# Rework of the prologue: interleaved split of the contraction axis, one 32-partition copy of the condition weights, grouped adapter loads, reordered weight preparation and a tensor-engine warm-up

A Trainium2 kernel in raw Bass, reviewed for correctness before it was run.

## The reference

~~~python
import numpy as np
import jax
import jax.numpy as jnp
def _softmax(x, axis=-1):
    return jax.nn.softmax(x, axis=axis)
def _gelu(x):
    return jax.nn.gelu(x, approximate=True)
def _silu(x):
    return jax.nn.silu(x)
def _sigmoid(x):
    return jax.nn.sigmoid(x)
def _layernorm(x, axis=-1, eps=1e-05):
    m = jnp.mean(x, axis=axis, keepdims=True)
    v = jnp.var(x, axis=axis, keepdims=True)
    return (x - m) / jnp.sqrt(v + eps)
def _scatter_add(tgt, idx, src, axis=0):
    return tgt.at[idx].add(src)
def _segment_sum(src, seg, n):
    return jax.ops.segment_sum(src, seg, n)
kernel_name = 'mk_cond_resid_d2_seqx_r8_648957'
def setup_inputs(seed: int=0):
    np.random.seed(seed)
    _w = jnp.asarray
    def _rec_inputs():
        import jax
        import jax.numpy as jnp
        _rk = jax.random.key(seed)
        x = -7.109e-05 + 0.9999 * jax.random.normal(jax.random.fold_in(_rk, 1), (64, 32, 512), jnp.float32)
        _lenS = 32 - jax.random.randint(jax.random.fold_in(_rk, 7), (64,), 0, max(1, 32 // 4) + 1, jnp.int32)
        _lenS2 = 32 - jax.random.randint(jax.random.fold_in(_rk, 8), (64,), 0, max(1, 32 // 4) + 1, jnp.int32)
        itok_B_0_15 = jax.random.randint(jax.random.fold_in(_rk, 11), (64,), 0, 16, jnp.int32)
        itok_B_0_23 = jax.random.randint(jax.random.fold_in(_rk, 12), (64,), 0, 24, jnp.int32)
        return (x, itok_B_0_15, itok_B_0_23)
    x, itok_B_0_15, itok_B_0_23 = _rec_inputs()
    def _L0_cond_setup():
        import jax, jax.numpy as jnp
        import numpy as np
        B, C, T = (64, 32, 512)
        S, D = (16, 32)
        key = jax.random.key(seed)
        k1, k2, k3 = jax.random.split(key, 3)
        x = jax.random.normal(k1, (B, C, T), dtype=jnp.float32)
        condition = jax.random.randint(k2, (B,), 0, S, dtype=jnp.int64)
        bound = float(np.sqrt(6.0 / C))
        weights = jax.random.uniform(k3, (S, C, D), dtype=jnp.float32, minval=-bound, maxval=bound)
        return {'x': x, 'condition': condition, 'weights': weights}
    _L0_cond_all = _L0_cond_setup()
    _L0_cond_in = {k: v for k, v in _L0_cond_all.items() if k in ('weights',)}
    del _L0_cond_all
    def _L1_cond_setup():
        import jax, jax.numpy as jnp
        import numpy as np
        R = 16
        ALPHA = 32
        SCALING = ALPHA / R
        SLOTS = 32
        IN_F = 512
        OUT_F = 512
        B, T = (8, 128)
        key = jax.random.key(seed)
        k1, k2, k3, k4, k5, k6 = jax.random.split(key, 6)
        x = jax.random.normal(k1, (B, T, IN_F), dtype=jnp.float32)
        adapter_mapping = jax.random.randint(k2, (B,), 0, SLOTS, dtype=jnp.int32)
        W = jax.random.normal(k3, (OUT_F, IN_F), dtype=jnp.float32) * 0.02
        b = jax.random.normal(k4, (OUT_F,), dtype=jnp.float32) * 0.02
        lora_As = jax.random.normal(k5, (SLOTS, IN_F, R), dtype=jnp.float32) * 0.02
        lora_Bs = jax.random.normal(k6, (SLOTS, R, OUT_F), dtype=jnp.float32) * 0.02
        return {'x': x, 'adapter_mapping': adapter_mapping, 'W': W, 'b': b, 'lora_As': lora_As, 'lora_Bs': lora_Bs}
    _L1_cond_all = _L1_cond_setup()
    _L1_cond_in = {k: v for k, v in _L1_cond_all.items() if k in ('W', 'b', 'lora_As', 'lora_Bs')}
    del _L1_cond_all
    return {'x': x, 'itok_B_0_15': itok_B_0_15, 'itok_B_0_23': itok_B_0_23, 'L0_cond_weights': _L0_cond_in['weights'], 'L1_cond_W': _L1_cond_in['W'], 'L1_cond_b': _L1_cond_in['b'], 'L1_cond_lora_As': _L1_cond_in['lora_As'], 'L1_cond_lora_Bs': _L1_cond_in['lora_Bs']}
def reference(x, itok_B_0_15, itok_B_0_23, L0_cond_weights, L1_cond_W, L1_cond_b, L1_cond_lora_As, L1_cond_lora_Bs):
    import jax
    import jax.numpy as jnp
    def _L0_cond_ref(x, condition, weights):
        import jax, jax.numpy as jnp
        import numpy as np
        B, C, T = (64, 32, 512)
        S, D = (16, 32)
        W = weights[condition]
        return jnp.einsum('bct,bcd->bdt', x, W)
    def _L1_cond_ref(x, adapter_mapping, W, b, lora_As, lora_Bs):
        import jax, jax.numpy as jnp
        import numpy as np
        R = 16
        ALPHA = 32
        SCALING = ALPHA / R
        SLOTS = 32
        IN_F = 512
        OUT_F = 512
        B, T = (8, 128)
        base_out = jnp.einsum('bti,oi->bto', x, W) + b
        A = lora_As[adapter_mapping]
        Bm = lora_Bs[adapter_mapping]
        lora_h = jnp.einsum('bti,bir->btr', x, A)
        lora_out = jnp.einsum('btr,bro->bto', lora_h, Bm)
        return base_out + lora_out * SCALING
    x = x + _L0_cond_ref(x, itok_B_0_15, L0_cond_weights)
    x = x + _L1_cond_ref(x, itok_B_0_23, L1_cond_W, L1_cond_b, L1_cond_lora_As, L1_cond_lora_Bs)
    return x
_drawn_inputs = setup_inputs
def setup_inputs(seed=0):
    import zlib
    import numpy as np
    out = dict(_drawn_inputs(seed))
    spreads = {}
    factors = {'L1_cond_b': 5.712}
    for name, (base, spread) in spreads.items():
        noise = np.random.default_rng([zlib.crc32(name.encode()), seed]).standard_normal(out[name].shape)
        drawn = base * np.exp(spread * noise) if base else spread * noise
        out[name] = jnp.asarray(drawn.astype(out[name].dtype))
    for name, factor in factors.items():
        out[name] = (out[name] * factor).astype(out[name].dtype)
    return out
~~~

## The kernel before

This version passed the check below.

~~~python
from contextlib import ExitStack
import concourse.bass as bass
from concourse import mybir
F32 = mybir.dt.float32
F32R = mybir.dt.float32r
I32 = mybir.dt.int32
U32 = mybir.dt.uint32
ALU = mybir.AluOpType
AX_X = mybir.AxisListType.X
P = 128
ALPHA = 32
def lora_residual_program(nc, x, cond, adapter, w0, w, bias, lora_a, lora_b, out):
    B, C, T = x.shape
    S0 = w0.shape[0]
    SLOTS, _, R = lora_a.shape
    O = w.shape[0]
    SCALING = float(ALPHA // R)
    J = P // C
    TILES = B // J
    KC = T // P
    HALF = O // 2
    HJ = J // 2
    AC = HJ * R
    NW = AC + HALF
    WROW = AC + HALF + AC
    A_AT = (0, AC + HALF)
    MOV = (0, AC)
    H_PS = (0, HALF)
    Y_PS = (AC, 0)
    assert C == 32 and 2 * R == 32 and J == 4 and O == T == 512 and TILES % 2 == 0
    x_rows = x.rearrange("b c t -> (b c) t")
    out_rows = out.rearrange("b c t -> (b c) t")
    with ExitStack() as ctx:
        def sb(name, shape, dt):
            return ctx.enter_context(nc.sbuf_tensor(name, shape, dt))
        def sem(name):
            return ctx.enter_context(nc.semaphore(name))
        ident = sb("ident", [P, P], F32)
        own_mask = sb("own_mask", [P, P], F32)
        pick = sb("pick", [P, J], F32)
        part = sb("part", [P, 1], I32)
        r_int = sb("r_int", [P, 1], I32)
        r_of_p = sb("r_of_p", [P, 1], F32)
        eye32 = sb("eye32", [P, C], F32)
        cond_sb = sb("cond_sb", [1, B], I32)
        ad_sb = sb("ad_sb", [P, B], I32)
        ad_pick = sb("ad_pick", [P, TILES, J], F32)
        ad_row = sb("ad_row", [P, TILES], F32)
        b_index = sb("b_index", [P, TILES], U32)
        b_index_slot = [sb(f"b_index_slot{s}", [P, 1], U32) for s in range(2)]
        w0_all = sb("w0_all", [P, S0, C], F32)
        m_blocks = [sb(f"m_blocks{s}", [P, P], F32) for s in range(2)]
        w_nat = sb("w_nat", [P, KC, T], F32)
        wa = sb("wa", [P, KC, 2, 2, WROW], F32R)
        a_raw = sb("a_raw", [P, SLOTS * KC, R], F32)
        a_split = sb("a_split", [P, SLOTS * KC, 2, R], F32R)
        bias_sb = sb("bias_sb", [P, O], F32)
        b_raw = [sb(f"b_raw{s}", [P, O], F32) for s in range(2)]
        b_hi = [sb(f"b_hi{s}", [P, O], F32R) for s in range(2)]
        b_lo = [sb(f"b_lo{s}", [P, O], F32R) for s in range(2)]
        x_sb = [sb(f"x_sb{s}", [P, T], F32) for s in range(2)]
        x1_hi = [sb(f"x1_hi{s}", [P, T], F32R) for s in range(2)]
        x1_lo = [sb(f"x1_lo{s}", [P, T], F32R) for s in range(2)]
        h_split = [sb(f"h_split{s}", [P, J, 2, R], F32R) for s in range(2)]
        ht_sb = [sb(f"ht_sb{s}", [P, P], F32R) for s in range(2)]
        y_sb = [sb(f"y_sb{s}", [P, O], F32) for s in range(2)]
        y_ps = [ctx.enter_context(nc.psum_tensor(f"y_ps{s}", [P, 2, 512], F32)) for s in range(2)]
        x1_ps = [ctx.enter_context(nc.psum_tensor(f"x1_ps{s}", [P, T], F32)) for s in range(2)]
        ht_ps = [ctx.enter_context(nc.psum_tensor(f"ht_ps{s}", [P, 512], F32)) for s in range(2)]
        cond_loaded = sem("cond_loaded")
        ad_loaded = sem("ad_loaded")
        w0_loaded = sem("w0_loaded")
        w_loaded = [sem(f"w_loaded{c}") for c in range(KC)]
        a_loaded = sem("a_loaded")
        bias_loaded = sem("bias_loaded")
        x_loaded = [sem(f"x_loaded{s}") for s in range(2)]
        b_gathered = [sem(f"b_gathered{s}") for s in range(2)]
        y_stored = [sem(f"y_stored{s}") for s in range(2)]
        ident_zero = sem("ident_zero")
        ident_ready = sem("ident_ready")
        part_ready = sem("part_ready")
        m_zero = sem("m_zero")
        dve_chain = sem("dve_chain")
        w0_ready = sem("w0_ready")
        w_plus_i = sem("w_plus_i")
        wt_ps_ready = sem("wt_ps_ready")
        w_hi_ready = sem("w_hi_ready")
        w_ready = sem("w_ready")
        a_hi_ready = sem("a_hi_ready")
        a_split_ready = sem("a_split_ready")
        b_index_ready = sem("b_index_ready")
        b_index_copied = sem("b_index_copied")
        m_ready = sem("m_ready")
        a_ready = sem("a_ready")
        b_hi_ready = sem("b_hi_ready")
        b_ready = sem("b_ready")
        x1_computed = sem("x1_computed")
        x1_hi_ready = sem("x1_hi_ready")
        x1_ready = sem("x1_ready")
        main_done = sem("main_done")
        h_hi_ready = sem("h_hi_ready")
        h_ready = sem("h_ready")
        ht_computed = sem("ht_computed")
        ht_ready = sem("ht_ready")
        lora_done = sem("lora_done")
        y_ready = sem("y_ready")
        block = ctx.enter_context(nc.Block())
        @block.sync
        def _(sp):
            sp.dma_start(cond_sb[:, :], cond.rearrange("(a b) -> a b", a=1)).then_inc(cond_loaded, 16)
            for j in range(J):
                sp.dma_start(w0_all[j * C:(j + 1) * C, :, :], w0.rearrange("s c d -> c s d")).then_inc(w0_loaded, 16)
            def load_x(u, s):
                sp.dma_start(x_sb[s][:, :], x_rows[bass.ds(u * P, P), :]).then_inc(x_loaded[s], 16)
            def store_y(u, s):
                sp.wait_ge(y_ready, u + 1)
                sp.dma_start(out_rows[bass.ds(u * P, P), :], y_sb[s][:, :]).then_inc(y_stored[s], 16)
            load_x(0, 0)
            load_x(1, 1)
            sp.dma_start(a_raw[:, :, :], lora_a.rearrange("s (k p) r -> p (s k) r", p=P)).then_inc(a_loaded, 16)
            sp.dma_start(bias_sb[:, :], bias.rearrange("(a o) -> a o", a=1).broadcast_to([P, O])).then_inc(bias_loaded, 16)
            sp.wait_ge(x1_computed, 1)
            load_x(2, 0)
            sp.wait_ge(x1_computed, 2)
            load_x(3, 1)
            with sp.Fori(0, TILES // 2 - 2) as i:
                for s in range(2):
                    u = 2 * i + s
                    store_y(u, s)
                    sp.wait_ge(x1_computed, u + 3)
                    load_x(u + 4, s)
            for u in range(TILES - 4, TILES):
                store_y(u, u % 2)
            for s in range(2):
                sp.wait_ge(y_stored[s], 16 * (TILES // 2))
        @block.gpsimd
        def _(pool):
            pool.memset(ident[:, :], 0.0).then_inc(ident_zero, 1)
            pool.wait_ge(ident_zero, 1)
            pool.affine_select(out=ident[:, :], in_=ident[:, :], compare_op=ALU.not_equal, fill=1.0,
                               base=0, pattern=[[-1, P]], channel_multiplier=1).then_inc(ident_ready, 1)
            pool.iota(part[:, :], pattern=[[0, 1]], base=0, channel_multiplier=1).then_inc(part_ready, 1)
            adapters = [pool.alloc_register(f"adapter{j}") for j in range(J)]
            def take_index(u, s, first=False):
                if not first:
                    pool.wait_ge(b_ready, u - 1)
                pool.tensor_copy(b_index_slot[s][:, :], b_index[:, bass.ds(u, 1)]).then_inc(b_index_copied, 1)
            def place_a(u, s, first=False):
                pool.load(adapters, ad_sb[0:1, bass.ds(u * J, J)])
                if not first:
                    pool.wait_ge(main_done, u - 1)
                    pool.wait_ge(b_index_copied, u + 1)
                for j in range(J):
                    slot = pool.snap(adapters[j], min_val=0, max_val=SLOTS - 1)
                    at = A_AT[s] + (j % HJ) * R
                    last = pool.tensor_copy(
                        wa[:, :, :, j // HJ, at:at + R],
                        a_split[:, bass.ds(slot * KC, KC), :, :])
                last.then_inc(a_ready, 1)
            def gather_b(s):
                pool.indirect_dma_start(
                    b_raw[s][:, :], None, lora_b.rearrange("s r o -> (s r) o"),
                    bass.IndirectOffsetOnAxis(ap=b_index_slot[s][:, 0:1], axis=0)).then_inc(b_gathered[s], 16)
            pool.wait_ge(b_index_ready, 1)
            take_index(0, 0, first=True)
            take_index(1, 1, first=True)
            pool.wait_ge(b_index_copied, 2)
            gather_b(0)
            gather_b(1)
            pool.wait_ge(a_split_ready, 1)
            place_a(0, 0, first=True)
            place_a(1, 1, first=True)
            with pool.Fori(1, TILES // 2) as i:
                for s in range(2):
                    u = 2 * i + s
                    take_index(u, s)
                    place_a(u, s)
                    gather_b(s)
        @block.scalar
        def _(act):
            act.dma_start(ad_sb[:, :], adapter.rearrange("(a b) -> a b", a=1).broadcast_to([P, B])).then_inc(ad_loaded, 16)
            for k in range(KC):
                act.dma_start(w_nat[:, k, :], w[k * P:(k + 1) * P, :]).then_inc(w_loaded[k], 16)
            conds = [act.alloc_register(f"cond{j}") for j in range(J)]
            def build_m(u, s, first=False):
                act.load(conds, cond_sb[0:1, bass.ds(u * J, J)])
                if not first:
                    act.wait_ge(x1_computed, u - 1)
                for j in range(J):
                    slot = act.snap(conds[j], min_val=0, max_val=S0 - 1)
                    q = slice(j * C, (j + 1) * C)
                    last = act.copy(m_blocks[s][q, j * C:(j + 1) * C], w0_all[q, bass.ds(slot, 1), :])
                last.then_inc(m_ready, 1)
            def round_x1(u, s, first=False):
                act.wait_ge(x1_computed, u + 1)
                if not first:
                    act.wait_ge(main_done, u - 1)
                act.copy(x1_hi[s][:, :], x1_ps[s][:, :]).then_inc(x1_hi_ready, 1)
            def round_b(u, s, n, first=False):
                act.wait_ge(b_gathered[s], 16 * (n + 1))
                if not first:
                    act.wait_ge(lora_done, u - 1)
                act.copy(b_hi[s][:, :], b_raw[s][:, :]).then_inc(b_hi_ready, 1)
            def round_h(u, s, first=False):
                act.wait_ge(main_done, u + 1)
                if not first:
                    act.wait_ge(ht_computed, u - 1)
                act.copy(h_split[s][:, :, 0, :].rearrange("p (a j) r -> p a j r", a=2),
                         y_ps[s][:, :, H_PS[s]:H_PS[s] + AC].rearrange("p a (j r) -> p a j r", j=HJ)
                         ).then_inc(h_hi_ready, 1)
            act.wait_ge(cond_loaded, 16)
            act.wait_ge(w0_ready, 1)
            act.wait_ge(m_zero, 2)
            build_m(0, 0, first=True)
            build_m(1, 1, first=True)
            for k in range(KC):
                act.wait_ge(wt_ps_ready, k + 1)
                act.copy(wa[:, k, 0, :, AC:AC + HALF],
                         y_ps[k // 2][:, k % 2, :].rearrange("p (a o) -> p a o", a=2)).then_inc(w_hi_ready, 1)
            round_x1(0, 0, first=True)
            act.wait_ge(a_loaded, 16)
            act.copy(a_split[:, :, 0, :], a_raw[:, :, :]).then_inc(a_hi_ready, 1)
            round_x1(1, 1, first=True)
            build_m(2, 0)
            round_b(0, 0, 0, first=True)
            def step(u, s, n, first=False, more_x=True, more_m=True):
                round_h(u - 1, 1 - s, first=first)
                if more_x:
                    round_x1(u + 1, 1 - s)
                if more_m:
                    build_m(u + 2, s)
                round_b(u, s, n, first=first)
            step(1, 1, 0, first=True)
            step(2, 0, 1, first=True)
            with act.Fori(1, TILES // 2 - 2) as i:
                step(2 * i + 1, 1, i)
                step(2 * i + 2, 0, i + 1)
            step(TILES - 3, 1, TILES // 2 - 2)
            step(TILES - 2, 0, TILES // 2 - 1, more_m=False)
            step(TILES - 1, 1, TILES // 2 - 1, more_x=False, more_m=False)
            round_h(TILES - 1, 1)
        @block.vector
        def _(dve):
            chained = [0]
            def link(ins):
                chained[0] += 1
                ins.then_inc(dve_chain, 1)
                dve.wait_ge(dve_chain, chained[0])
            for s in range(2):
                nc.vector.memset(m_blocks[s][:, :], 0.0).then_inc(m_zero, 1)
            nc.vector.memset(pick[:, :], 0.0)
            link(nc.vector.memset(own_mask[:, :], 0.0))
            for j in range(J):
                q = slice(j * C, (j + 1) * C)
                nc.vector.memset(own_mask[q, q], SCALING)
                last = nc.vector.memset(pick[q, j:j + 1], float(R))
            link(last)
            dve.wait_ge(part_ready, 1)
            link(nc.vector.tensor_single_scalar(r_int[:, :], part[:, :], R - 1, ALU.bitwise_and))
            link(nc.vector.tensor_copy(r_of_p[:, :], r_int[:, :]))
            dve.wait_ge(ad_loaded, 16)
            link(nc.vector.tensor_tensor(ad_pick[:, :, :], ad_sb[:, :].rearrange("p (u j) -> p u j", j=J),
                                         pick[:, :].rearrange("p (a j) -> p a j", a=1).broadcast_to([P, TILES, J]), ALU.mult))
            link(nc.vector.reduce_sum(ad_row[:, :], ad_pick[:, :, :], AX_X))
            nc.vector.tensor_scalar(b_index[:, :], ad_row[:, :], r_of_p[:, 0:1], None,
                                    ALU.add).then_inc(b_index_ready, 1)
            dve.wait_ge(ident_ready, 1)
            for j in range(J):
                q = slice(j * C, (j + 1) * C)
                last = nc.vector.tensor_copy(eye32[q, :], ident[q, q])
            link(last)
            dve.wait_ge(w0_loaded, 16 * J)
            nc.vector.tensor_tensor(w0_all[:, :, :], w0_all[:, :, :],
                                    eye32[:, :].rearrange("p (a d) -> p a d", a=1).broadcast_to([P, S0, C]),
                                    ALU.add).then_inc(w0_ready, 1)
            for k in range(KC):
                dve.wait_ge(w_loaded[k], 16)
                nc.vector.tensor_tensor(w_nat[:, k, k * P:(k + 1) * P], w_nat[:, k, k * P:(k + 1) * P],
                                        ident[:, :], ALU.add).then_inc(w_plus_i, 1)
            for k in range(KC):
                dve.wait_ge(w_hi_ready, k + 1)
                nc.vector.tensor_tensor(wa[:, k, 1, :, AC:AC + HALF],
                                        y_ps[k // 2][:, k % 2, :].rearrange("p (a o) -> p a o", a=2),
                                        wa[:, k, 0, :, AC:AC + HALF], ALU.subtract).then_inc(w_ready, 1)
            def rest_x1(u, s):
                dve.wait_ge(x1_hi_ready, u + 1)
                nc.vector.tensor_tensor(x1_lo[s][:, :], x1_ps[s][:, :], x1_hi[s][:, :],
                                        ALU.subtract).then_inc(x1_ready, 1)
            def rest_b(u, s):
                dve.wait_ge(b_hi_ready, u + 1)
                nc.vector.tensor_tensor(b_lo[s][:, :], b_raw[s][:, :], b_hi[s][:, :],
                                        ALU.subtract).then_inc(b_ready, 1)
            def rest_h(u, s):
                dve.wait_ge(h_hi_ready, u + 1)
                nc.vector.tensor_tensor(
                    h_split[s][:, :, 1, :].rearrange("p (a j) r -> p a j r", a=2),
                    y_ps[s][:, :, H_PS[s]:H_PS[s] + AC].rearrange("p a (j r) -> p a j r", j=HJ),
                    h_split[s][:, :, 0, :].rearrange("p (a j) r -> p a j r", a=2),
                    ALU.subtract).then_inc(h_ready, 1)
            def mask_ht(u, s, first=False):
                dve.wait_ge(ht_computed, u + 1)
                if not first:
                    dve.wait_ge(lora_done, u - 1)
                nc.vector.tensor_tensor(ht_sb[s][:, :], ht_ps[s][:, 0:P], own_mask[:, :],
                                        ALU.mult).then_inc(ht_ready, 1)
            def finish_y(u, s, n, first=False):
                dve.wait_ge(lora_done, u + 1)
                if not first:
                    dve.wait_ge(y_stored[s], 16 * n)
                nc.vector.tensor_tensor(
                    y_sb[s][:, :].rearrange("p (a o) -> p a o", a=2),
                    y_ps[s][:, :, Y_PS[s]:Y_PS[s] + HALF],
                    bias_sb[:, :].rearrange("p (a o) -> p a o", a=2), ALU.add).then_inc(y_ready, 1)
            rest_x1(0, 0)
            dve.wait_ge(a_hi_ready, 1)
            nc.vector.tensor_tensor(a_split[:, :, 1, :], a_raw[:, :, :], a_split[:, :, 0, :],
                                    ALU.subtract).then_inc(a_split_ready, 1)
            rest_x1(1, 1)
            rest_b(0, 0)
            dve.wait_ge(bias_loaded, 16)
            def step(u, s, n, first=False, more_x=True):
                rest_h(u - 1, 1 - s)
                mask_ht(u - 1, 1 - s, first=first)
                if more_x:
                    rest_x1(u + 1, 1 - s)
                rest_b(u, s)
                finish_y(u - 1, 1 - s, n, first=first)
            step(1, 1, 0, first=True)
            step(2, 0, 0, first=True)
            with dve.Fori(1, TILES // 2 - 1) as i:
                step(2 * i + 1, 1, i)
                step(2 * i + 2, 0, i)
            step(TILES - 1, 1, TILES // 2 - 1, more_x=False)
            rest_h(TILES - 1, 1)
            mask_ht(TILES - 1, 1)
            finish_y(TILES - 1, 1, TILES // 2 - 1)
        @block.tensor
        def _(pe):
            def x1_of(u, s, n, first=False):
                pe.wait_ge(x_loaded[s], 16 * (n + 1))
                pe.wait_ge(m_ready, u + 1)
                if not first:
                    pe.wait_ge(x1_ready, u - 1)
                for k in range(KC):
                    last = nc.tensor.matmul(x1_ps[s][:, k * P:(k + 1) * P], x_sb[s][:, k * P:(k + 1) * P],
                                            m_blocks[s][:, :], start=True, stop=True)
                last.then_inc(x1_computed, 1)
            def main_chunk(s, k):
                for half in range(2):
                    for lo_x, lo_w in ((0, 0), (0, 1), (1, 0)):
                        last = nc.tensor.matmul(
                            y_ps[s][:, half, 0:NW], (x1_lo if lo_x else x1_hi)[s][:, k * P:(k + 1) * P],
                            wa[:, k, lo_w, half, MOV[s]:MOV[s] + NW],
                            start=(k == 0 and not lo_x and not lo_w), stop=(k == KC - 1 and lo_x == 1),
                            skip_group_check=True)
                return last
            def main_first(u, s, first=False):
                pe.wait_ge(x1_ready, u + 1)
                pe.wait_ge(a_ready, u + 1)
                if not first:
                    pe.wait_ge(y_ready, u - 1)
                main_chunk(s, 0)
            def transpose_h(u, s):
                pe.wait_ge(h_ready, u + 1)
                nc.tensor.transpose(ht_ps[s][:, 0:P], h_split[s][:, :, :, :].rearrange("p j e r -> p (j e r)").bitcast(F32),
                                    ident[:, :]).then_inc(ht_computed, 1)
            def lora(u, s):
                pe.wait_ge(ht_ready, u + 1)
                pe.wait_ge(b_ready, u + 1)
                for half in range(2):
                    for b_part in (b_hi, b_lo):
                        last = nc.tensor.matmul(
                            y_ps[s][:, half, Y_PS[s]:Y_PS[s] + HALF], ht_sb[s][:, :],
                            b_part[s][:, half * HALF:(half + 1) * HALF], start=False, stop=True,
                            skip_group_check=True)
                last.then_inc(lora_done, 1)
            pe.wait_ge(w_plus_i, KC)
            for k in range(KC):
                for ok in range(KC):
                    last = nc.tensor.transpose(y_ps[k // 2][:, k % 2, ok * P:(ok + 1) * P],
                                               w_nat[:, ok, k * P:(k + 1) * P], ident[:, :])
                last.then_inc(wt_ps_ready, 1)
            x1_of(0, 0, 0, first=True)
            x1_of(1, 1, 0, first=True)
            pe.wait_ge(w_ready, KC)
            main_first(0, 0, first=True)
            for k in range(1, KC):
                last = main_chunk(0, k)
            last.then_inc(main_done, 1)
            x1_of(2, 0, 1)
            def step(u, s, n_x=None, first=False):
                main_first(u, s, first=first)
                transpose_h(u - 1, 1 - s)
                main_chunk(s, 1)
                main_chunk(s, 2)
                lora(u - 1, 1 - s)
                main_chunk(s, 3).then_inc(main_done, 1)
                if n_x is not None:
                    x1_of(u + 2, s, n_x)
            step(1, 1, 1, first=True)
            step(2, 0, 2)
            with pe.Fori(1, TILES // 2 - 2) as i:
                step(2 * i + 1, 1, i + 1)
                step(2 * i + 2, 0, i + 2)
            step(TILES - 3, 1, TILES // 2 - 1)
            step(TILES - 2, 0)
            step(TILES - 1, 1)
            transpose_h(TILES - 1, 1)
            lora(TILES - 1, 1)
_INS = ["x", "itok_B_0_15", "itok_B_0_23", "L0_cond_weights", "L1_cond_W", "L1_cond_b",
        "L1_cond_lora_As", "L1_cond_lora_Bs"]
def kernel(**inputs):
    import numpy as _np
    import concourse.bacc as _bacc
    from concourse import mybir as _mybir
    from concourse.bass_utils import run_bass_kernel_spmd as _run
    nc = _bacc.Bacc("TRN2", target_bir_lowering=False, num_devices=1)
    arrays, args = {}, []
    for name in _INS:
        a = _np.ascontiguousarray(inputs[name])
        arrays[f"in_{name}"] = a
        args.append(nc.dram_tensor(f"in_{name}", a.shape, _mybir.dt.from_np(a.dtype), kind="ExternalInput").ap())
    shape = inputs["x"].shape
    args.append(nc.dram_tensor("out", shape, _mybir.dt.float32, kind="ExternalOutput").ap())
    lora_residual_program(nc, *args)
    r = _run(nc, [arrays], core_ids=[0])
    return r.results[0]["out"]
~~~

## The change

The change shortens the time before the first tile. The contraction axis is split as `t = m*256 + 2*p + e`, so that each adapter-A descriptor carries two adjacent rows, and the A tensor and W are loaded in pieces whose processing starts as each piece lands. The condition weights are loaded once on 32 partitions instead of four times, and the scalar engine copies them into the diagonal blocks. The tensor engine runs a few matmuls on a zeroed block while the loads are in flight, so that its clock is up when real work begins.

~~~diff
--- before.py
+++ after.py
@@ -17,8 +17,12 @@
     SCALING = float(ALPHA // R)
     J = P // C
     TILES = B // J
     KC = T // P
+    KM = KC // 2
+    TM = T // KM
+    A_GROUPS = 4
+    WARM_UP = 14
     HALF = O // 2
     HJ = J // 2
     AC = HJ * R
     NW = AC + HALF
@@ -40,16 +44,15 @@
         pick = sb("pick", [P, J], F32)
         part = sb("part", [P, 1], I32)
         r_int = sb("r_int", [P, 1], I32)
         r_of_p = sb("r_of_p", [P, 1], F32)
-        eye32 = sb("eye32", [P, C], F32)
         cond_sb = sb("cond_sb", [1, B], I32)
         ad_sb = sb("ad_sb", [P, B], I32)
         ad_pick = sb("ad_pick", [P, TILES, J], F32)
         ad_row = sb("ad_row", [P, TILES], F32)
         b_index = sb("b_index", [P, TILES], U32)
         b_index_slot = [sb(f"b_index_slot{s}", [P, 1], U32) for s in range(2)]
-        w0_all = sb("w0_all", [P, S0, C], F32)
+        w0_all = sb("w0_all", [C, S0, C], F32)
         m_blocks = [sb(f"m_blocks{s}", [P, P], F32) for s in range(2)]
         w_nat = sb("w_nat", [P, KC, T], F32)
         wa = sb("wa", [P, KC, 2, 2, WROW], F32R)
         a_raw = sb("a_raw", [P, SLOTS * KC, R], F32)
@@ -69,10 +72,10 @@
         ht_ps = [ctx.enter_context(nc.psum_tensor(f"ht_ps{s}", [P, 512], F32)) for s in range(2)]
         cond_loaded = sem("cond_loaded")
         ad_loaded = sem("ad_loaded")
         w0_loaded = sem("w0_loaded")
-        w_loaded = [sem(f"w_loaded{c}") for c in range(KC)]
-        a_loaded = sem("a_loaded")
+        w_loaded = [sem(f"w_loaded{m}") for m in range(KM)]
+        a_loaded = [sem(f"a_loaded{g}") for g in range(A_GROUPS)]
         bias_loaded = sem("bias_loaded")
         x_loaded = [sem(f"x_loaded{s}") for s in range(2)]
         b_gathered = [sem(f"b_gathered{s}") for s in range(2)]
         y_stored = [sem(f"y_stored{s}") for s in range(2)]
@@ -104,21 +107,32 @@
         ht_ready = sem("ht_ready")
         lora_done = sem("lora_done")
         y_ready = sem("y_ready")
         block = ctx.enter_context(nc.Block())
+        def a_group(g):
+            n = SLOTS // A_GROUPS * KC
+            return slice(g * n, (g + 1) * n)
+        def a_dma(eng, g):
+            n = SLOTS // A_GROUPS
+            eng.dma_start(a_raw[:, a_group(g), :].rearrange("p (a e) r -> p a (e r)", e=2),
+                          lora_a[g * n:(g + 1) * n].rearrange("s (m p e) r -> p (s m) (e r)", p=P, e=2)
+                          ).then_inc(a_loaded[g], 16)
+        def chunk_of_t(k):
+            m, e = divmod(k, 2)
+            return slice(m * TM + e, (m + 1) * TM, 2)
         @block.sync
         def _(sp):
             sp.dma_start(cond_sb[:, :], cond.rearrange("(a b) -> a b", a=1)).then_inc(cond_loaded, 16)
-            for j in range(J):
-                sp.dma_start(w0_all[j * C:(j + 1) * C, :, :], w0.rearrange("s c d -> c s d")).then_inc(w0_loaded, 16)
+            sp.dma_start(w0_all[:, :, :], w0.rearrange("s c d -> c s d")).then_inc(w0_loaded, 16)
             def load_x(u, s):
                 sp.dma_start(x_sb[s][:, :], x_rows[bass.ds(u * P, P), :]).then_inc(x_loaded[s], 16)
             def store_y(u, s):
                 sp.wait_ge(y_ready, u + 1)
                 sp.dma_start(out_rows[bass.ds(u * P, P), :], y_sb[s][:, :]).then_inc(y_stored[s], 16)
             load_x(0, 0)
+            a_dma(sp, 0)
+            a_dma(sp, 2)
             load_x(1, 1)
-            sp.dma_start(a_raw[:, :, :], lora_a.rearrange("s (k p) r -> p (s k) r", p=P)).then_inc(a_loaded, 16)
             sp.dma_start(bias_sb[:, :], bias.rearrange("(a o) -> a o", a=1).broadcast_to([P, O])).then_inc(bias_loaded, 16)
             sp.wait_ge(x1_computed, 1)
             load_x(2, 0)
             sp.wait_ge(x1_computed, 2)
@@ -166,9 +180,9 @@
             take_index(1, 1, first=True)
             pool.wait_ge(b_index_copied, 2)
             gather_b(0)
             gather_b(1)
-            pool.wait_ge(a_split_ready, 1)
+            pool.wait_ge(a_split_ready, A_GROUPS)
             place_a(0, 0, first=True)
             place_a(1, 1, first=True)
             with pool.Fori(1, TILES // 2) as i:
                 for s in range(2):
@@ -177,20 +191,25 @@
                     place_a(u, s)
                     gather_b(s)
         @block.scalar
         def _(act):
+            for m in range(KM):
+                act.dma_start(w_nat[:, :, m * TM:(m + 1) * TM],
+                              w.rearrange("(k p) t -> p k t", p=P)[:, :, m * TM:(m + 1) * TM]).then_inc(w_loaded[m], 16)
             act.dma_start(ad_sb[:, :], adapter.rearrange("(a b) -> a b", a=1).broadcast_to([P, B])).then_inc(ad_loaded, 16)
-            for k in range(KC):
-                act.dma_start(w_nat[:, k, :], w[k * P:(k + 1) * P, :]).then_inc(w_loaded[k], 16)
+            a_dma(act, 1)
+            a_dma(act, 3)
+            act.wait_ge(m_zero, 1)
+            act.copy(m_blocks[1][:, :], m_blocks[0][:, :]).then_inc(m_zero, 1)
             conds = [act.alloc_register(f"cond{j}") for j in range(J)]
             def build_m(u, s, first=False):
                 act.load(conds, cond_sb[0:1, bass.ds(u * J, J)])
                 if not first:
                     act.wait_ge(x1_computed, u - 1)
                 for j in range(J):
                     slot = act.snap(conds[j], min_val=0, max_val=S0 - 1)
                     q = slice(j * C, (j + 1) * C)
-                    last = act.copy(m_blocks[s][q, j * C:(j + 1) * C], w0_all[q, bass.ds(slot, 1), :])
+                    last = act.copy(m_blocks[s][q, q], w0_all[:, bass.ds(slot, 1), :])
                 last.then_inc(m_ready, 1)
             def round_x1(u, s, first=False):
                 act.wait_ge(x1_computed, u + 1)
                 if not first:
@@ -212,15 +231,22 @@
             act.wait_ge(w0_ready, 1)
             act.wait_ge(m_zero, 2)
             build_m(0, 0, first=True)
             build_m(1, 1, first=True)
-            for k in range(KC):
+            def round_w(k):
                 act.wait_ge(wt_ps_ready, k + 1)
                 act.copy(wa[:, k, 0, :, AC:AC + HALF],
                          y_ps[k // 2][:, k % 2, :].rearrange("p (a o) -> p a o", a=2)).then_inc(w_hi_ready, 1)
+            def round_a(g):
+                act.wait_ge(a_loaded[g], 16)
+                act.copy(a_split[:, a_group(g), 0, :], a_raw[:, a_group(g), :]).then_inc(a_hi_ready, 1)
+            round_w(0)
+            round_w(1)
             round_x1(0, 0, first=True)
-            act.wait_ge(a_loaded, 16)
-            act.copy(a_split[:, :, 0, :], a_raw[:, :, :]).then_inc(a_hi_ready, 1)
+            round_w(2)
+            round_w(3)
+            for g in range(A_GROUPS):
+                round_a(g)
             round_x1(1, 1, first=True)
             build_m(2, 0)
             round_b(0, 0, 0, first=True)
             def step(u, s, n, first=False, more_x=True, more_m=True):
@@ -245,44 +271,48 @@
             def link(ins):
                 chained[0] += 1
                 ins.then_inc(dve_chain, 1)
                 dve.wait_ge(dve_chain, chained[0])
-            for s in range(2):
-                nc.vector.memset(m_blocks[s][:, :], 0.0).then_inc(m_zero, 1)
+            nc.vector.memset(m_blocks[0][:, :], 0.0).then_inc(m_zero, 1)
             nc.vector.memset(pick[:, :], 0.0)
             link(nc.vector.memset(own_mask[:, :], 0.0))
             for j in range(J):
                 q = slice(j * C, (j + 1) * C)
                 nc.vector.memset(own_mask[q, q], SCALING)
                 last = nc.vector.memset(pick[q, j:j + 1], float(R))
             link(last)
-            dve.wait_ge(part_ready, 1)
-            link(nc.vector.tensor_single_scalar(r_int[:, :], part[:, :], R - 1, ALU.bitwise_and))
-            link(nc.vector.tensor_copy(r_of_p[:, :], r_int[:, :]))
-            dve.wait_ge(ad_loaded, 16)
-            link(nc.vector.tensor_tensor(ad_pick[:, :, :], ad_sb[:, :].rearrange("p (u j) -> p u j", j=J),
-                                         pick[:, :].rearrange("p (a j) -> p a j", a=1).broadcast_to([P, TILES, J]), ALU.mult))
-            link(nc.vector.reduce_sum(ad_row[:, :], ad_pick[:, :, :], AX_X))
-            nc.vector.tensor_scalar(b_index[:, :], ad_row[:, :], r_of_p[:, 0:1], None,
-                                    ALU.add).then_inc(b_index_ready, 1)
+            def row_indices():
+                dve.wait_ge(part_ready, 1)
+                link(nc.vector.tensor_single_scalar(r_int[:, :], part[:, :], R - 1, ALU.bitwise_and))
+                link(nc.vector.tensor_copy(r_of_p[:, :], r_int[:, :]))
+                dve.wait_ge(ad_loaded, 16)
+                link(nc.vector.tensor_tensor(ad_pick[:, :, :], ad_sb[:, :].rearrange("p (u j) -> p u j", j=J),
+                                             pick[:, :].rearrange("p (a j) -> p a j", a=1).broadcast_to([P, TILES, J]), ALU.mult))
+                link(nc.vector.reduce_sum(ad_row[:, :], ad_pick[:, :, :], AX_X))
+                nc.vector.tensor_scalar(b_index[:, :], ad_row[:, :], r_of_p[:, 0:1], None,
+                                        ALU.add).then_inc(b_index_ready, 1)
             dve.wait_ge(ident_ready, 1)
-            for j in range(J):
-                q = slice(j * C, (j + 1) * C)
-                last = nc.vector.tensor_copy(eye32[q, :], ident[q, q])
-            link(last)
-            dve.wait_ge(w0_loaded, 16 * J)
+            dve.wait_ge(w0_loaded, 16)
             nc.vector.tensor_tensor(w0_all[:, :, :], w0_all[:, :, :],
-                                    eye32[:, :].rearrange("p (a d) -> p a d", a=1).broadcast_to([P, S0, C]),
+                                    ident[0:C, 0:C].rearrange("p (a d) -> p a d", a=1).broadcast_to([C, S0, C]),
                                     ALU.add).then_inc(w0_ready, 1)
-            for k in range(KC):
-                dve.wait_ge(w_loaded[k], 16)
-                nc.vector.tensor_tensor(w_nat[:, k, k * P:(k + 1) * P], w_nat[:, k, k * P:(k + 1) * P],
-                                        ident[:, :], ALU.add).then_inc(w_plus_i, 1)
-            for k in range(KC):
+            for m in range(KM):
+                dve.wait_ge(w_loaded[m], 16)
+                for k in range(2 * m, 2 * m + 2):
+                    last = nc.vector.tensor_tensor(w_nat[:, k, k * P:(k + 1) * P], w_nat[:, k, k * P:(k + 1) * P],
+                                                   ident[:, :], ALU.add)
+                last.then_inc(w_plus_i, 1)
+                if m == 0:
+                    row_indices()
+            def rest_w(k):
                 dve.wait_ge(w_hi_ready, k + 1)
                 nc.vector.tensor_tensor(wa[:, k, 1, :, AC:AC + HALF],
                                         y_ps[k // 2][:, k % 2, :].rearrange("p (a o) -> p a o", a=2),
                                         wa[:, k, 0, :, AC:AC + HALF], ALU.subtract).then_inc(w_ready, 1)
+            def rest_a(g):
+                dve.wait_ge(a_hi_ready, g + 1)
+                nc.vector.tensor_tensor(a_split[:, a_group(g), 1, :], a_raw[:, a_group(g), :],
+                                        a_split[:, a_group(g), 0, :], ALU.subtract).then_inc(a_split_ready, 1)
             def rest_x1(u, s):
                 dve.wait_ge(x1_hi_ready, u + 1)
                 nc.vector.tensor_tensor(x1_lo[s][:, :], x1_ps[s][:, :], x1_hi[s][:, :],
                                         ALU.subtract).then_inc(x1_ready, 1)
@@ -310,12 +340,15 @@
                 nc.vector.tensor_tensor(
                     y_sb[s][:, :].rearrange("p (a o) -> p a o", a=2),
                     y_ps[s][:, :, Y_PS[s]:Y_PS[s] + HALF],
                     bias_sb[:, :].rearrange("p (a o) -> p a o", a=2), ALU.add).then_inc(y_ready, 1)
+            rest_w(0)
+            rest_w(1)
             rest_x1(0, 0)
-            dve.wait_ge(a_hi_ready, 1)
-            nc.vector.tensor_tensor(a_split[:, :, 1, :], a_raw[:, :, :], a_split[:, :, 0, :],
-                                    ALU.subtract).then_inc(a_split_ready, 1)
+            rest_w(2)
+            rest_w(3)
+            for g in range(A_GROUPS):
+                rest_a(g)
             rest_x1(1, 1)
             rest_b(0, 0)
             dve.wait_ge(bias_loaded, 16)
             def step(u, s, n, first=False, more_x=True):
@@ -341,9 +374,9 @@
                 pe.wait_ge(m_ready, u + 1)
                 if not first:
                     pe.wait_ge(x1_ready, u - 1)
                 for k in range(KC):
-                    last = nc.tensor.matmul(x1_ps[s][:, k * P:(k + 1) * P], x_sb[s][:, k * P:(k + 1) * P],
+                    last = nc.tensor.matmul(x1_ps[s][:, k * P:(k + 1) * P], x_sb[s][:, chunk_of_t(k)],
                                             m_blocks[s][:, :], start=True, stop=True)
                 last.then_inc(x1_computed, 1)
             def main_chunk(s, k):
                 for half in range(2):
@@ -373,15 +406,21 @@
                             y_ps[s][:, half, Y_PS[s]:Y_PS[s] + HALF], ht_sb[s][:, :],
                             b_part[s][:, half * HALF:(half + 1) * HALF], start=False, stop=True,
                             skip_group_check=True)
                 last.then_inc(lora_done, 1)
-            pe.wait_ge(w_plus_i, KC)
-            for k in range(KC):
-                for ok in range(KC):
-                    last = nc.tensor.transpose(y_ps[k // 2][:, k % 2, ok * P:(ok + 1) * P],
-                                               w_nat[:, ok, k * P:(k + 1) * P], ident[:, :])
-                last.then_inc(wt_ps_ready, 1)
+            pe.wait_ge(m_zero, 1)
+            for _ in range(WARM_UP):
+                nc.tensor.matmul(ht_ps[0][:, 0:P], m_blocks[0][:, :], m_blocks[0][:, :], start=True, stop=True)
+            def transpose_w(m):
+                pe.wait_ge(w_plus_i, m + 1)
+                for k in range(2 * m, 2 * m + 2):
+                    for ok in range(KC):
+                        last = nc.tensor.transpose(y_ps[m][:, k % 2, ok * P:(ok + 1) * P],
+                                                   w_nat[:, ok, chunk_of_t(k)], ident[:, :])
+                    last.then_inc(wt_ps_ready, 1)
+            transpose_w(0)
             x1_of(0, 0, 0, first=True)
+            transpose_w(1)
             x1_of(1, 1, 0, first=True)
             pe.wait_ge(w_ready, KC)
             main_first(0, 0, first=True)
             for k in range(1, KC):
~~~

## The check

The check is the build for the chip, then a run in the instruction-level simulator with its race detector on. The run must end, and the outputs must be finite and agree with the reference within bounds. The ways it can end:

A. it passes
B. a data race: two accesses to the same memory (SBUF, PSUM or DRAM) that nothing orders, a PSUM bank conflict among them
C. a semaphore race: a wait that different increments can meet, or an increment or clear that is not ordered with a wait and can change what the wait sees
D. deadlock or hang: instructions wait on each other for ever, whether the build finds the cycle, the simulator stops, or the run times out
E. NaN or inf turns up in an output or on the way
F. wrong values: finite, but they differ from the reference by more than the check allows
G. a read of memory that was never written or still holds another tile's data, or an access out of bounds
H. the build refuses the kernel: no space, an operand or instruction that the hardware rules do not allow, or a check of the builder such as low-precision accumulation
I. the chip stops the program with an error

## The review, before the run

**Warm-up against `m_blocks[0]` (least trusted).** PE does `pe.wait_ge(m_zero, 1)` and then issues 14 matmuls that read all of `m_blocks[0]` as both operands.
- The writer that follows is ACT's `build_m(0, 0, first=True)`, through `act.copy(m_blocks[s][q, q], w0_all[:, bass.ds(slot, 1), :])`.
- Before that copy ACT waits on `cond_loaded` (an SP DMA), `w0_ready` (DVE) and `m_zero >= 2` (DVE's memset plus ACT's own copy).
- DVE's path to `w0_ready` waits on its own chain, `ident_ready` (Pool) and `w0_loaded` (DMA). Nothing in that set comes from PE.
- The first semaphore that PE raises is `wt_ps_ready`, and ACT waits for it in `round_w(0)`, after both `build_m` calls. With `first=True` the `x1_computed` wait is skipped.
- So the reads by the warm-up matmuls and the writes to the four 32x32 diagonal blocks are unordered.

The timing is also close. A 128-column matmul takes about 107 ns cold by the Trainium skill's TensorE page, so 14 take at least 1.5 µs, and fp32 operands may take longer. The writer is held by little more than the waits above, among them a small DMA of roughly 2 µs and one DVE add.

The warm-up result in `ht_ps[0]` is discarded, so the values would survive. The memory conflict remains. The earlier version had no PE read of `m_blocks` before `m_ready`, so `first=True` was sound there.

**`m_zero` with two incrementing engines.** ACT increments only after it has seen 1, so DVE's increment always comes first. PE's wait for 1 can be met only by the memset, and ACT's wait for 2 needs both. This looks sound.

**Interleaved axis.** `chunk_of_t(k)` gives `m*256 + e` with step 2, which is 128 columns.
- A uses `(m p e)`, and its destination index is `s*4 + 2m + e`, so `k = 2m + e`.
- The x1 matmuls and the W transposes both use `chunk_of_t`. All three agree, and the sum over t does not depend on order.

**W halves.** The diagonal adds for `k = 0, 1` lie in columns 0..255, which is half 0. `transpose_w(0)` reads only those columns, for every `ok`. The half-1 DMA and adds touch columns 256..511. `w_plus_i` reaches 2, and the waits are for 1 and 2.

**PSUM.** Chunk k still uses `y_ps[k//2][:, k%2, :]`, one bank each. DVE follows ACT through `w_hi_ready`. `main_first` waits `w_ready >= 4`, after all readers. Warm-up and `transpose_h` share `ht_ps[0]`, both on PE in order, and no other engine reads it before `ht_computed`.

**A groups.** There are four semaphores at 16 each. `a_hi_ready` and `a_split_ready` run to 4, and Pool waits for `A_GROUPS`.

**Engine order.** PE runs transpose 0, x1(0), transpose 1, x1(1). ACT rounds w0, w1, x1(0), w2, w3, A, x1(1), and DVE follows the same order. `row_indices` needs only `ad_loaded` and `part_ready`. No cycle is found.

**`w0_all` on 32 partitions.** One DMA now gives 16, and DVE waits for 16. The two inputs of the DVE add both start at partition 0. ACT reads partition 0 and writes partition 32j. The skill's different-quadrant restriction concerns two inputs of a Vector instruction, so this single-input copy should build.

**Uninitialised reads.** `m_blocks[1]` is filled by a full copy from the zeroed block, and ACT waits for that copy (`m_zero >= 2`) before `build_m`. `pick` and `own_mask` are unchanged.

**Numerics.** The hi/lo split arithmetic is unchanged.

Chances: A 8%, B 82%, C 4%, D 1%, E 0.5%, F 1.5%, G 0.5%, H 2%, I 0.5%.

Forecast: B

## The result

The version failed with a data race.

~~~text
RaceCondition: Single-core race (core 0)
WRITE(m_blocks0) without proper synchronization with prior op READ(m_blocks0) which is PE instruction #14, but this WRITE is only synchronized with PE instructions through #0.
Prior Instruction I-959 :  PE Matmult out=[dt.float32@ht_ps0_set:[[512, 128], [1, 128]]] in=[dt.float32@m_blocks0_set:[[128, 128], [1, 128]], dt.float32@m_blocks0_set:[[128, 128], [1, 128]]] start_tensor_calc=True stop_tensor_calc=True tile_size=(128, 128) tile_position=(0, 0) 
Current Instruction I-383 : ACT TensorCopy out=[dt.float32@m_blocks0_set:[[128, 32], [1, 32]]] in=[dt.float32@w0_all_set:R[Activation_tmp_388][[512, 32], [1, 32]]] 
~~~

## The repair

A later version passed the same check. Against the failing version:

~~~diff
--- before.py
+++ after.py
@@ -3,6 +3,7 @@
 from concourse import mybir
 F32 = mybir.dt.float32
 F32R = mybir.dt.float32r
+BF16 = mybir.dt.bfloat16
 I32 = mybir.dt.int32
 U32 = mybir.dt.uint32
 ALU = mybir.AluOpType
@@ -45,6 +46,7 @@
         part = sb("part", [P, 1], I32)
         r_int = sb("r_int", [P, 1], I32)
         r_of_p = sb("r_of_p", [P, 1], F32)
+        zeros = sb("zeros", [P, 512], BF16)
         cond_sb = sb("cond_sb", [1, B], I32)
         ad_sb = sb("ad_sb", [P, B], I32)
         ad_pick = sb("ad_pick", [P, TILES, J], F32)
@@ -82,6 +84,7 @@
         ident_zero = sem("ident_zero")
         ident_ready = sem("ident_ready")
         part_ready = sem("part_ready")
+        zeros_ready = sem("zeros_ready")
         m_zero = sem("m_zero")
         dve_chain = sem("dve_chain")
         w0_ready = sem("w0_ready")
@@ -272,6 +275,7 @@
                 chained[0] += 1
                 ins.then_inc(dve_chain, 1)
                 dve.wait_ge(dve_chain, chained[0])
+            nc.vector.memset(zeros[:, :], 0.0).then_inc(zeros_ready, 1)
             nc.vector.memset(m_blocks[0][:, :], 0.0).then_inc(m_zero, 1)
             nc.vector.memset(pick[:, :], 0.0)
             link(nc.vector.memset(own_mask[:, :], 0.0))
@@ -407,9 +411,9 @@
                             b_part[s][:, half * HALF:(half + 1) * HALF], start=False, stop=True,
                             skip_group_check=True)
                 last.then_inc(lora_done, 1)
-            pe.wait_ge(m_zero, 1)
+            pe.wait_ge(zeros_ready, 1)
             for _ in range(WARM_UP):
-                nc.tensor.matmul(ht_ps[0][:, 0:P], m_blocks[0][:, :], m_blocks[0][:, :], start=True, stop=True)
+                nc.tensor.matmul(ht_ps[0][:, :], zeros[:, 0:P], zeros[:, :], start=True, stop=True)
             def transpose_w(m):
                 pe.wait_ge(w_plus_i, m + 1)
                 for k in range(2 * m, 2 * m + 2):
~~~

## Which parts matter

Each of these was run through the same check:

- only the part of the repair at lines 6 to 6 (from `I32 = mybir.dt.int32`) of the failing version: failed with a data race, as before
- only the part of the repair at lines 85 to 85 (from `m_zero = sem("m_zero")`) of the failing version: failed with a data race, as before
- the repair without its part at lines 275 to 275 (from `nc.vector.memset(m_blocks[0][:, :], 0.0).then_inc(m_zero, 1)`) of the failing version: deadlocked ("DeadlockException: Deadlock detected! / simulate(): machine quiescent with 61 timeline(s) still parked — deadlock: /   core 0 I-143: parked on SemWait { wait: SyncWait { sync_type: semaphore, id: 128, ant_name: Some("a_split_ready"), wait_mode: sem_ge_imm, wait_value: Some(4), wait_reg: None }, receive_overhead_ns: 8 }")
- the repair without its part at lines 410 to 412 (from `pe.wait_ge(m_zero, 1)`) of the failing version: failed with a data race, as before

## Why

The race is between the new warm-up loop on PE and the first `build_m` call on ACT.

The warm-up waits on `pe.wait_ge(m_zero, 1)` and then runs `nc.tensor.matmul(ht_ps[0][:, 0:P], m_blocks[0][:, :], m_blocks[0][:, :], start=True, stop=True)` 14 times (`WARM_UP = 14`). The wait orders these reads after DVE's memset of `m_blocks[0]`. Nothing orders them before the next write: no matmul in the loop carries a `then_inc`, and ACT waits on no later PE signal before that write.

That next write is `act.copy(m_blocks[s][q, q], w0_all[:, bass.ds(slot, 1), :])` in `build_m(0, 0, first=True)`. Before it, ACT waits on four things:
- `m_zero` at 1, from DVE's memset.
- `cond_loaded`, from an SP load.
- `w0_ready`, from DVE, which itself waited on `ident_ready` from Pool and `w0_loaded` from an SP load.
- `m_zero` at 2, whose second increment is ACT's own copy into `m_blocks[1]`.

None of these passes through PE. `first=True` skips `act.wait_ge(x1_computed, u - 1)`. The first semaphore PE raises is `wt_ps_ready`, and ACT first waits on it in `round_w(0)`, after both early `build_m` calls.

The message matches this. The prior read writes `ht_ps0` and takes `m_blocks0` as both operands, which only the warm-up does. It is PE instruction #14, which agrees with the last of 14 matmuls. "Only synchronized with PE instructions through #0" agrees with ACT holding no PE signal.

The write is a copy out of `w0_all` through a register, so it is `build_m`. The later `build_m(2, 0)` waits on `x1_computed`, which PE raises after the warm-up, so it does not fit "#0". In the version before the change, PE's first read of `m_blocks[0]` came after `m_ready`, so skipping the wait was sound.

The repair gives the warm-up its own operand:
- a `zeros` tile that DVE fills once and nobody rewrites;
- a semaphore `zeros_ready`;
- a PE wait on that semaphore;
- matmuls that read `zeros`.

PE then reads `m_blocks[0]` only in `x1_of`, after `pe.wait_ge(m_ready, u + 1)`. This is a cure, because the conflicting access is gone.

The partial runs show which lines act:
- Adding only the `BF16` name, or only the new semaphore, leaves the race.
- Leaving the PE lines unrepaired also leaves it.
- Leaving out the memset leaves `zeros_ready` at 0, and the run deadlocks. PE stops at its wait at the head of its stream, before `transpose_w(0)`. ACT therefore waits for `wt_ps_ready` in `round_w(0)`, which stands before `round_a`. DVE waits for `w_hi_ready` in `rest_w(0)`, which stands before `rest_a`. Pool waits for `a_split_ready` at 4, which is the parked wait in the message.

So the PE lines remove the race, and the tile, the semaphore and the memset are what those lines need. The bfloat16 dtype and the move from 128 to 512 columns were not run apart from the rest. By the code, neither bears on the race.

A different repair would keep `m_blocks[0]`, put an increment on the last warm-up matmul and make ACT wait for it before `build_m(0, 0)`. That is not run, and it would tie the block build to the warm-up. The message does not say which of the four diagonal copies was caught.

## On a chip

By the code, the race would probably do no harm to the output on a chip. PE only reads `m_blocks[0]`, and what lands in `ht_ps[0]` is replaced by `transpose_h` before `mask_ht` reads it. The passing earlier version reused `ht_ps[0]` through transposes alone, which supports that they overwrite; nothing was run on a chip.

## The review in hindsight

The review was right in letter and in place. The step that decided it was listing every semaphore ACT waits on before its first write to `m_blocks[0]`, and tracing each to its source: "Nothing in that set comes from PE." It then checked that the first PE signal, `wt_ps_ready`, is waited for only after both early `build_m` calls, and that `first=True` skips the remaining wait.

The paragraph that begins "The timing is also close" is not needed for the finding. The tool's message speaks of which PE instructions the write is synchronized with, and says nothing of durations.

Observing that the warm-up result is discarded, yet still counting the conflict, kept harmless values from being taken for a pass.

## What to carry to other kernels

When a warm-up or dummy instruction borrows a live buffer as its operand, it becomes a reader of that buffer, and the next writer must be ordered after its completion, on another engine by waiting for a signal that covers it. Waiting for the buffer to be filled orders only one side. Recheck every `first=True` path that skips a wait, because the waits that remain may not cover a reader added later. An operand that is written once and never again, with its own ready semaphore, removed the conflict here.
